# A change to a kernel

A Trainium2 kernel in raw Bass. Each change is traced through the code before it is run; then its result is given, and at the end why.

## The inputs

From the reference program:

~~~python
kernel_name = 'mk_conv_preact_d4_conv_nhwc256_0eda12'
~~~

The reference program's inputs, by name, type and shape:

~~~text
x: float32 [8, 32, 32, 256]
L0_conv_Wq: float32 [256, 256]
L0_conv_Wk: float32 [256, 256]
L0_conv_Wv: float32 [256, 256]
L0_conv_Wo: float32 [256, 256]
L0_conv_ln_g: float32 [32]
L0_conv_ln_b: float32 [32]
L1_conv_W_up: float32 [1024, 256]
L1_conv_conv_w: float32 [512, 1, 4]
L1_conv_conv_b: float32 [512]
L1_conv_Wq: float32 [128, 4, 4]
L1_conv_Wk: float32 [128, 4, 4]
L1_conv_Wv: float32 [128, 4, 4]
L1_conv_W_i: float32 [8, 1536]
L1_conv_b_i: float32 [8]
L1_conv_W_f: float32 [8, 1536]
L1_conv_b_f: float32 [8]
L1_conv_norm_w: float32 [512]
L1_conv_skip: float32 [512]
L1_conv_W_down: float32 [256, 512]
L2_conv_qkv_w: float32 [768, 256]
L2_conv_qkv_b: float32 [768]
L2_conv_proj_w: float32 [256, 256]
L2_conv_proj_b: float32 [256]
L2_conv_rpb: float32 [8, 13, 13]
L3_conv_w_qkv: float32 [768, 256]
L3_conv_w_qn: float32 [32]
L3_conv_w_kn: float32 [32]
L3_conv_w_wp: float32 [16, 256]
L3_conv_b_wp: float32 [16]
L3_conv_w_on: float32 [256]
L3_conv_w_out: float32 [256, 256]
~~~

## The kernel

This version passes the check below. Parts that the changes do not touch are left out, as marked.

~~~python
import concourse.bass as bass
from concourse import mybir
from contextlib import ExitStack
import numpy as np
F32 = mybir.dt.float32
BF16 = mybir.dt.bfloat16
ALU = mybir.AluOpType
ACT = mybir.ActivationFunctionType
AX = mybir.AxisListType
B, SIDE, C = 8, 32, 256
T = SIDE * SIDE
P = 128
NT = T // P
HALVES = C // P
ROWS = P // SIDE
NH = 8
HD = C // NH
BANK = 512
INNER = 512
DH = INNER // NH
# ... lines 21 to 23 left out
NEG = -1.0e30
MASKW = (2 * (NT - 1) * ROWS + ROWS) * SIDE
class Layer:
    def __init__(self, nc, ctx, tag):
        self.nc, self.ctx, self.tag, self.sems = nc, ctx, tag, []
        self.ps = ctx.enter_context(nc.psum_tensor(tag + "_psum", [P, 8 * BANK], F32))
    def sb(self, name, shape, dt=F32):
        return self.ctx.enter_context(self.nc.sbuf_tensor(self.tag + "_" + name, shape, dt))
    def sem(self, name):
        s = self.ctx.enter_context(self.nc.semaphore(self.tag + "_" + name))
        self.sems.append(s)
        return s
# ... lines 36 to 43 left out
        self.sem, self.n = sem, 0
# ... lines 45 to 50 left out
def shape_constants():
# ... lines 52 to 99 left out
    c["outside"] = np.tile(np.where(inside, 0.0, NEG), (1, STEP)).astype(f)
# ... lines 101 to 117 left out
def groupnorm(nc, L, g, x_in, xn, bank, b, load=None):
    with nc.Block() as block:
# ... lines 120 to 124 left out
        def _(dve):
# ... lines 126 to 135 left out
            nc.vector.tensor_tensor(g.mv[:, :, 1], g.mv[:, :, 1], g.sq[:, :], ALU.add).then_inc(g.chan, 1)
# ... lines 137 to 141 left out
            nc.vector.tensor_scalar(g.sq[:, :], g.sq[:, :], 0.0, 1e-5, ALU.max, ALU.add).then_inc(g.var, 1)
# ... lines 143 to 189 left out
class Split:
# ... lines 191 to 194 left out
    def __init__(self, L, parts=None):
# ... lines 196 to 201 left out
    def scalar(self, nc, act, qk, ready=None):
        for g in range(HALVES):
            if ready is not None:
                act.wait_ge(ready, HALVES + g + 1)
            for part in range(3):
                for side in range(2):
# ... lines 208 to 210 left out
                    nc.scalar.activation(self.parts[part][:, u, :], qk[:, u, :], ACT.Copy).then_inc(self.part_ready, 1)
# ... lines 212 to 254 left out
    def region(self, name):
        c0 = self.first + self.where(name)[0] * self.width
        return self.ps[:, c0:c0 + self.width]
# ... lines 258 to 271 left out
class Groups:
# ... lines 273 to 298 left out
    def combine(self, nc, dve, step):
# ... lines 300 to 305 left out
        nc.vector.tensor_tensor(self.mv[:, :, 1], self.mv[:, :, 1], self.sqm[:, :], ALU.add).then_inc(self.got_moments, 1)
# ... lines 307 to 312 left out
    def collect(self, nc, dve, ring, b):
# ... lines 314 to 316 left out
        nc.vector.tensor_scalar(self.negm[:, :], src[:, :, 0], -1.0, 0.0, ALU.mult,
                                ALU.add).then_inc(ring.took(("gn", b)), 1)
    def variance(self, nc, pool, step, ring, b):
# ... lines 320 to 322 left out
        nc.gpsimd.tensor_scalar(self.var[:, :], self.var[:, :], 0.0, 1e-5, ALU.max, ALU.add).then_inc(self.got_var, 1)
    def root(self, nc, act, b):
# ... lines 325 to 327 left out
        nc.scalar.activation(self.rstd[:, :], self.rstd[:, :], ACT.Exp, scale=-0.5).then_inc(self.got_root, 1)
    def apply(self, nc, pool, xn, b, hf, s=slice(0, T)):
        return nc.gpsimd.tensor_scalar(xn[:, hf, s], self.x(b)[:, hf, s], self.negm[:, hf:hf + 1], self.rstd[:, hf:hf + 1],
                                       ALU.add, ALU.mult)
TILE = 4
KEYS = TILE + WIN - 1
NKEY = KEYS * KEYS
BANDS = SIDE // TILE
STEP = 4
# ... lines 337 to 354 left out
def layer0(nc, A, x, y, added):
    with ExitStack() as ctx:
        L = Layer(nc, ctx, "l0")
        PS = L.ps
        ring = Ring(L, layer0_order(), 3, 0, T)
        vstep, pstep = Chain(L.sem("vstep")), Chain(L.sem("pstep"))
        wq = L.sb("wq", [P, HALVES, C])
# ... lines 362 to 368 left out
        ln_g = L.sb("ln_g", [P, 1])
        ln_b = L.sb("ln_b", [P, 1])
        ones = L.sb("ones", [P, HD])
# ... lines 372 to 378 stand in the diff
        probs = L.sb("probs", [P, 2, 4, BANK])
        sizes = L.sb("sizes", [P, 5, 4, BANK])
        O = L.sb("O", [P, HALVES, T])
# ... lines 382 to 386 left out
        xn_ready, sw_ready, rot_done = L.sem("xn_ready"), L.sem("sw_ready"), L.sem("rot_done")
        sized, weighed, summed = L.sem("sized"), L.sem("weighed"), L.sem("summed")
# ... lines 389 to 395 stand in the diff
            (wq[:, :, :], wview(A["L0_WqT"])), (wk[:, :, :], wview(A["L0_WkT"])),
            (wv[:, :, :], wview(A["L0_WvT"])), (wo[:, :, :], wview(A["L0_WoT"])),
# ... lines 398 to 401 left out
        with nc.Block() as block:
            @block.vector
            def _(dve):
                nc.vector.memset(ones[:, :], 1.0)
                heads = wv[:, :, :].rearrange("p k (h d) -> p k h d", d=HD)
                vstep(dve, nc.vector.tensor_reduce(wmean[:, :, :], heads, axis=AX.X, op=ALU.add))
                vstep(dve, nc.vector.tensor_scalar(wmean[:, :, :], wmean[:, :, :], 1.0 / HD, 0.0, ALU.mult, ALU.add))
                vstep(dve, nc.vector.tensor_tensor(heads, heads, wmean[:, :, :].unsqueeze(3).to_broadcast([P, HALVES, NH, HD]),
# ... lines 410 to 432 left out
        with nc.Block() as block:
            @block.sync
            def _(sp):
# ... lines 436 to 442 left out
                for b in range(B + 1):
                    if b > 0 and b + 1 < B:
# ... lines 445 to 457 stand in the diff
                    kind, H = name[0], name[1]
                    if kind == "gn":
# ... lines 460 to 463 left out
                    if kind in ("q", "k"):
                        pe.wait_ge(xn_ready, HALVES * (b + 1))
                        ring.may_fill(pe, name)
                        for n in range(2):
                            i = project(nc, out[:, n * BANK:(n + 1) * BANK], wq if kind == "q" else wk, xT[b % 2], g, n * BANK, (n + 1) * BANK)
# ... lines 469 to 548 left out
            def _(dve):
# ... lines 550 to 566 left out
                def variance(H):
                    name, g = ("var", H), H % HALVES
                    dve.wait_ge(den_ready, 2 * (H + 1))
                    for a in range(2):
                        half_full(name, a)
                        s = slice(a * BANK, (a + 1) * BANK)
                        i = nc.vector.scalar_tensor_tensor(D[:, g, s], D[:, g, s], 1e-5, ring.region(name)[:, s], ALU.mult, ALU.add)
                    i.then_inc(ring.took(name), 1)
                def normalise(H):
                    g = H % HALVES
                    dve.wait_ge(inv_ready, H + 1)
# ... lines 578 to 588 stand in the diff
                    s0 = (NT - 1 - J) * ROWS * SIDE + m * BANK
                    if N >= 2:
                        dve.wait_ge(weighed, N - 1)
# ... lines 592 to 626 left out
            def _(act):
                LN_SET = "natural_log_exp_and_others"
                def values(H):
                    name, g = ("v", H), H % HALVES
                    ring.is_full(act, name)
                    nc.scalar.activation(V[:, :, g * P:(g + 1) * P], ring.region(name).rearrange("p (t c) -> p t c", c=P),
                                         ACT.Copy).then_inc(ring.took(name), 1)
# ... lines 634 to 643 left out
                def copy_output(k):
# ... lines 645 to 648 left out
                    nc.scalar.activation(O[:, g, s], PS[:, 6 * BANK:7 * BANK], ACT.Copy).then_inc(o_copied, 1)
                def copy_sums(k):
                    g, s = halved(k)
                    act.wait_ge(summed, (k + 1) * PAIRS)
                    nc.scalar.activation(D[:, g, s], PS[:, 7 * BANK:8 * BANK], ACT.Copy).then_inc(d_copied, 1)
# ... lines 654 to 658 left out
                def inverse(H):
# ... lines 660 to 665 left out
                    nc.scalar.activation(D[:, g, :], D[:, g, :], ACT.Exp, scale=-0.5).then_inc(inv_ready, 1)
                def gelu(H):
# ... lines 668 to 671 left out
                    nc.scalar.activation(to, O[:, H % HALVES, :], ACT.Gelu, bias=ln_b[:, :], scale=ln_g[:, :]).then_inc(g_ready, 1)
# ... lines 673 to 704 left out
            def _(pool):
# ... lines 706 to 731 left out
                def add_pair(p):
                    pool.wait_ge(sized, 2 * p + 2)
                    nc.gpsimd.dma_start(sizes[:, slot(2 * p), :, :], sizes[:, slot(2 * p + 1), :, :],
                                        accum_op=ALU.add).then_inc(added[p % 3], 16)
# ... lines 736 to 778 left out
def layer1(nc, A, x, y, rows_c, rows_e):
    with ExitStack() as ctx:
        L = Layer(nc, ctx, "l1")
        PS = L.ps
        ring = Ring(L, layer1_order(), 3, 0, T)
        vstep, astep, pstep = Chain(L.sem("vstep")), Chain(L.sem("astep")), Chain(L.sem("pstep"))
        wup = L.sb("w_up", [P, HALVES, 2 * INNER])
        wq = L.sb("w_query", [P, IT, P])
# ... lines 787 to 806 left out
        res = [L.sb(f"res{s}", [P, HALVES, BANK]) for s in range(2)]
# ... lines 808 to 847 left out
        res_loaded, stored = [L.sem(f"res_loaded{s}") for s in range(2)], [L.sem(f"stored{s}") for s in range(2)]
        folded, wq_ready, consts_ready = L.sem("folded"), L.sem("wq_ready"), L.sem("consts_ready")
        first_loaded, rest_loaded = L.sem("first_loaded"), L.sem("rest_loaded")
# ... lines 851 to 867 left out
        with nc.Block() as block:
            @block.sync
            def _(sp):
# ... lines 871 to 877 left out
                def spread_e(N):
# ... lines 879 to 882 left out
                    for r in range(2):
                        src = rows_e[N // CHUNKS % 2].rearrange("(i r) n -> r i n", r=2)[r][:, chunk(N)].partition_broadcast(DH)
                        sp.dma_start(eb[r * DH:(r + 1) * DH, N % 2, :, :], src).then_inc(e_loaded[N % 2], 16)
# ... lines 886 to 889 left out
                def store(f):
                    ring.is_taken(sp, ("down", f))
                    b, hf = f // 2, f % 2
                    sp.dma_start(y[b, :, :, hf * BANK:(hf + 1) * BANK], res[f % 2][:, :, :]).then_inc(stored[f % 2], 16)
                def load_residual(f):
                    b, hf = f // 2, f % 2
                    if f >= 2:
                        sp.wait_ge(stored[f % 2], 16 * (f // 2))
                    sp.dma_start(res[f % 2][:, :, :], x[b, :, :, hf * BANK:(hf + 1) * BANK]).then_inc(res_loaded[f % 2], 16)
                load(0)
                sp.dma_start(wup[:, :, :], ktiles(A["L1_WupT"], HALVES)).then_inc(first_loaded, 16)
                sp.dma_start(back[:, :, :, :].rearrange("p s i n -> p (s i n)"), A["L1_qkvT"]).then_inc(rest_loaded, 16)
                sp.dma_start(gw[:, :, :, :].rearrange("p s i n -> p (s i n)"), A["L1_gate_w"]).then_inc(rest_loaded, 16)
                sp.dma_start(wv[:, :, :].rearrange("p i n -> p (i n)"), A["L1_v"]).then_inc(rest_loaded, 16)
                sp.dma_start(wdn[:, :, :], ktiles(A["L1_WdownT"], IT)).then_inc(rest_loaded, 16)
                sp.dma_start(ident[:, :], A["ident"]).then_inc(rest_loaded, 16)
                sp.wait_ge(folded, 1)
# ... lines 907 to 940 left out
                for s in range(2):
                    sp.wait_ge(stored[s], 16 * UNITS // 2)
            @block.tensor
            def _(pe):
# ... lines 945 to 1034 left out
                def weigh(N):
# ... lines 1036 to 1044 left out
                    if not first(N):
                        pe.wait_ge(qw_ready, links(N))
                        pe.wait_ge(state_ready, links(N))
                        for h in range(NH):
                            r, i = (h % 2) * DH, h // 2
                            m = nc.tensor.matmul(out[r:r + DH, i * P:(i + 1) * P], state[r:r + DH, i, 0:DH],
                                                 qw[r:r + DH, N % 2, i, :], start=False, stop=(i == IT - 1))
                    m.then_inc(pv_done, 1)
                def sums(N):
# ... lines 1054 to 1057 left out
                    if N < LAST:
                        for r in range(2):
# ... lines 1060 to 1062 left out
                            if r == 0 and not first(N):
                                for i in range(IT):
                                    nc.tensor.matmul(out[32 * i:32 * i + 2, den], state[:, i, DH:D2], qw[:, N % 2, i, :],
                                                     start=False, stop=False)
                        if not last(N):
                            for h in range(NH):
                                r, i = (h % 2) * DH, h // 2
                                m = nc.tensor.matmul(out[r:r + DH, i * D2:(i + 1) * D2], kg[:, N % 2, h * DH:(h + 1) * DH],
# ... lines 1071 to 1077 left out
                def fold():
                    G = 2 * NH
                    pe.wait_ge(rest_loaded, 272)
                    for i in range(IT):
                        c0 = 6 * BANK + i * G
                        nc.tensor.matmul(PS[:, c0:c0 + G], back[:, 0, i, :], gw[:, 0, i, :], start=True, stop=False)
                        nc.tensor.matmul(PS[:, c0:c0 + G], back[:, 1, i, :], gw[:, 1, i, :], start=False, stop=True)
                    for i in range(IT):
                        c0 = 6 * BANK + (IT + i) * G
                        nc.tensor.matmul(PS[:, c0:c0 + G], back[:, 2, i, :], gw[:, 2, i, :], start=True, stop=True)
                    for i in range(IT):
                        m = nc.tensor.matmul(PS[:, 7 * BANK + i * P:7 * BANK + (i + 1) * P], back[:, 0, i, :], back[:, 1, i, :],
                                             start=True, stop=True)
                    m.then_inc(folded, 1)
# ... lines 1092 to 1104 stand in the diff
                        sums(N)
                    if 0 <= N + 1 < LAST:
                        scores(N + 1)
                        tokens(N + 1)
            @block.vector
            def _(dve):
# ... lines 1111 to 1118 left out
                def tokens(N):
                    u, t, name = N // CHUNKS, N % CHUNKS, ("xv", N)
                    ring.is_full(dve, name)
                    out = ring.region(name).rearrange("p (k h d) -> p k h d", k=2, d=DH)
                    if not last(N):
                        g = vals[:, u % 2, (2 * t + 1) * NH:(2 * t + 2) * NH]
                        nc.vector.tensor_tensor(kg[:, N % 2, :].rearrange("p (h d) -> p h d", d=DH), out[:, 0, :, :],
                                                g.unsqueeze(2).to_broadcast([P, NH, DH]), ALU.mult)
                    nc.vector.tensor_copy(v1[:, N % 2, :, 0:DH], out[:, 1, :, :]).then_inc(ring.took(name), 1)
# ... lines 1128 to 1174 left out
                def sums(N):
# ... lines 1176 to 1178 left out
                    if N < LAST:
                        if not last(N):
# ... lines 1181 to 1183 left out
                            else:
# ... lines 1185 to 1187 left out
                                nc.vector.tensor_tensor(state[:, :, :], faded[:, :, :], U, ALU.add).then_inc(state_ready, 1)
# ... lines 1189 to 1201 left out
                def variance(f):
                    ring.is_taken(dve, ("ud", 4 * (f + 1)))
                    dve.wait_ge(n_ready, f + 1)
                    nc.vector.scalar_tensor_tensor(VR[f % 2][:, :], NR[f % 2][:, :], 1.0e36, VR[f % 2][:, :], ALU.min,
                                                   ALU.add).then_inc(var_ready, 1)
                def scale(f):
# ... lines 1208 to 1213 left out
                def skip(f):
                    for i in range(IT):
                        ring.is_taken(dve, ("r", f, i // 2))
                        o = O[f % 2][:, i, :]
                        nc.vector.scalar_tensor_tensor(o, xa[f % 3][:, i, :], cols[:, 1, i:i + 1], o, ALU.mult,
                                                       ALU.add).then_inc(skipped, 1)
# ... lines 1220 to 1226 left out
                def residual(f):
                    name = ("down", f)
                    ring.is_full(dve, name)
                    dve.wait_ge(res_loaded[f % 2], 16 * (f // 2 + 1))
# ... lines 1231 to 1237 stand in the diff
                    nc.vector.memset(xm[0][:, :, 0:TAPS - 1], 0.0)
                    nc.vector.memset(wg[:, :, :], 0.0)
                    vstep(dve, nc.vector.memset(v1[:, :, :, :], 0.0))
                    for r in range(2):
                        nc.vector.memset(v1[:, :, :, :].rearrange("p s (i r) d -> p s i r d", r=2)[:, :, :, r, DH + r], 1.0)
                    dve.wait_ge(rest_loaded, 272)
                    heads = wv[:, :, :].rearrange("p i (r d) -> p i r d", r=2)
# ... lines 1245 to 1250 stand in the diff
                    dve.wait_ge(consts_ready, 1)
                conv_steps = 0
                for u, t in layer1_steps():
# ... lines 1254 to 1266 left out
                    if t == 2 and 0 <= f < UNITS:
                        scale(f)
                    if t == 3:
                        if 0 <= f < UNITS:
                            skip(f)
                            gate(f)
# ... lines 1273 to 1278 stand in the diff
                        sums(N)
                    if t == 0 and 0 <= f < UNITS:
                        variance(f)
            @block.scalar
            def _(act):
                def decay(N):
# ... lines 1285 to 1288 left out
                    for h in range(NH):
                        c0 = 2 * t * NH + h
                        i = nc.scalar.activation(E[:, N % 3, h, :], E[:, N % 3, h, :], ACT.Exp, scale=-1.0,
                                                 bias=vals[:, u % 2, c0:c0 + 1])
                    i.then_inc(exp_ready, 1)
                def token_values(n):
# ... lines 1295 to 1301 left out
                    nc.scalar.activation(to[:, :, 0, :], src[:, :, 0, :], ACT.Copy)
                    nc.scalar.activation(to[:, :, 1, :], src[:, :, 1, :], ACT.Exp)
                    nc.scalar.activation(vals[:, n % 2, NV:], ring.region(name)[:, NV:NV + IT * CHUNKS], ACT.Exp).then_inc(ring.took(name), 1)
                def up(n, p):
# ... lines 1306 to 1309 left out
                    nc.scalar.activation(xm[n % 2][:, 2 * p:2 * p + 2, TAPS - 1:], ring.region(name).rearrange("p (i n) -> p i n", i=2),
                                         ACT.Copy).then_inc(xm_ready, 1)
                    for a in range(2):
# ... lines 1313 to 1315 left out
                        m = nc.scalar.activation(xa[n % 3][:, i, :], ring.region(name)[:, a * BANK:(a + 1) * BANK], ACT.Identity,
                                                 bias=cols[:, 0, i:i + 1], scale=conv_w[:, i, TAPS - 1:TAPS])
# ... lines 1318 to 1332 left out
                def deviation(f):
                    ring.is_taken(act, ("ud", 4 * f + 3))
                    nc.scalar.activation(NR[f % 2][:, :], NR[f % 2][:, :], ACT.Square, bias=eps[:, :], scale=ROOT_EPS).then_inc(n_ready, 1)
                def inverse(f):
                    act.wait_ge(var_ready, f + 1)
                    astep(act, nc.scalar.activation(VR[f % 2][:, :], VR[f % 2][:, :], ACT.Ln))
                    nc.scalar.activation(VR[f % 2][:, :], VR[f % 2][:, :], ACT.Exp, scale=-0.5).then_inc(rs_ready, 1)
# ... lines 1340 to 1351 left out
                def row_exps(n):
                    act.wait_ge(args_ready, n + 1)
                    nc.scalar.activation(R4[:, :], R4[:, :], ACT.Exp, scale=-1.0).then_inc(e_ready, 1)
                    nc.scalar.activation(R1[n % 2][:, :], R1[n % 2][:, :], ACT.Exp, scale=-1.0).then_inc(m_ready, 1)
                def copy_queries(n, p):
# ... lines 1357 to 1361 left out
                    nc.scalar.activation(qq[n % 2][:, 2 * p:2 * p + 2, :].rearrange("p i n -> p (i n)"), ring.region(name),
                                         ACT.Copy).then_inc(ring.took(name), 1)
                def copy_out(N):
# ... lines 1365 to 1368 left out
                    bank = PS[:, (6 + N % 2) * BANK:(7 + N % 2) * BANK].rearrange("p (i n) -> p i n", n=P)
                    nc.scalar.activation(sq[:, N % 2, :, :], bank, ACT.Square).then_inc(squared, 1)
                    nc.scalar.activation(O[u % 2][:, :, chunk(N)], bank, ACT.Copy).then_inc(o_copied, 1)
                act.dma_start(norm.group_mean[:, :], A["group_mean"]).then_inc(first_loaded, 16)
                for dst, src in ((causal[:, :], A["causal"]), (gate_pick[:, :, :].rearrange("p s n -> p (s n)"), A["gate_pick"]),
# ... lines 1374 to 1378 left out
                    act.dma_start(dst, src).then_inc(rest_loaded, 16)
                LN_SET = "natural_log_exp_and_others"
                nc.scalar.preload_act_table_set(LN_SET)
                for u, t in layer1_steps():
# ... lines 1383 to 1396 left out
                        copy_queries(n, 1)
                    if t == 2 and 0 <= n < UNITS:
                        token_values(n)
                        row_exps(n)
                    if t == 3:
# ... lines 1402 to 1407 stand in the diff
                        copy_out(N)
                    if t == 0 and 0 <= f < UNITS:
# ... lines 1410 to 1420 stand in the diff
                    pool.wait_ge(c_loaded[N % 3], 16 * (N // 3 + 1))
                    e = E[:, N % 3, :, :]
                    nc.gpsimd.tensor_tensor(e, e, causal[:, :].unsqueeze(1).to_broadcast([P, NH, P]), ALU.subtract).then_inc(arg_ready, 1)
                def row_args(n):
# ... lines 1425 to 1438 left out
                    nc.gpsimd.tensor_tensor(R1[s][:, :], R1[s][:, :], R3[:, :], ALU.add).then_inc(args_ready, 1)
# ... lines 1440 to 1448 left out
                for u, t in layer1_steps():
# ... lines 1450 to 1457 left out
                    if t == 1:
                        if 0 <= n < UNITS:
                            row_args(n)
                        if b is not None:
                            apply(b)
                            if u == -2:
                                pool.wait_ge(consts_ready, 1)
# ... lines 1465 to 1472 left out
class Tiles:
# ... lines 1474 to 1495 left out
    def scores(self, nc, pe, N, add=None):
# ... lines 1497 to 1536 left out
    def add_and_low(self, nc, dve, N, adds, gain):
# ... lines 1538 to 1540 left out
        for i in range(STEP):
            c0 = N % 2 * BANK + i * NKEY
            nc.vector.tensor_tensor_reduce(out=self.logits[:, N % 4, i, :], in0=self.ps[:, c0:c0 + NKEY], in1=adds(N, i),
                                           scale=-gain, scalar=3.0e38, op0=ALU.add, op1=ALU.min,
# ... lines 1545 to 1560 left out
    def scale(self, nc, pool, N):
# ... lines 1562 to 1596 left out
def layer2(nc, A, x, y, vimg):
    with ExitStack() as ctx:
        L = Layer(nc, ctx, "l2")
        PS = L.ps
        ring = Ring(L, layer2_order(), 2, 6 * BANK, BANK)
# ... lines 1602 to 1616 left out
        stored = L.sem("stored")
        first_loaded, rest_loaded, bias_ready, q_cleared = (L.sem(n) for n in ("first_loaded", "rest_loaded", "bias_ready", "q_cleared"))
        with nc.Block() as block:
            @block.sync
            def _(sp):
# ... lines 1622 to 1627 left out
                def store(b, half):
# ... lines 1629 to 1631 left out
                    sp.dma_start(y[b, :, :, s], norm.x(b)[:, :, s]).then_inc(stored, 16)
                load(0)
                sp.dma_start(wqkv[:, :, :], A["L2_WqkvT"].rearrange("(k p) n -> p k n", k=HALVES)).then_inc(first_loaded, 16)
                sp.dma_start(wo[:, :, :], A["L2_WprojT"].rearrange("(k p) n -> p k n", k=HALVES)).then_inc(rest_loaded, 16)
                sp.dma_start(bias[:, :, :].rearrange("p k n -> p (k n)"), A["L2_bias"]).then_inc(rest_loaded, 16)
                sp.dma_start(window[:, :, :].rearrange("p k n -> p (k n)"), A["window"]).then_inc(rest_loaded, 16)
# ... lines 1638 to 1644 left out
                for b in range(B):
                    for n in range(STEPS):
                        if n == 5 and b > 0:
                            store(b - 1, 1)
                            if b + 2 < B:
                                sp.wait_ge(stored, 32 * b)
# ... lines 1651 to 1660 left out
                sp.wait_ge(stored, 32 * B)
            @block.tensor
            def _(pe):
# ... lines 1664 to 1690 left out
                pe.wait_ge(first_loaded, 32)
# ... lines 1692 to 1698 left out
                pe.wait_ge(rest_loaded, 96)
# ... lines 1700 to 1731 left out
            def _(dve):
                def to_image(b, u):
# ... lines 1734 to 1736 left out
                    nc.vector.tensor_scalar(keys[b % 2][:, g, half * BANK:(half + 1) * BANK], ring.region(name),
                                            qkv_b[:, HALVES + g:HALVES + g + 1], None, ALU.add).then_inc(ring.took(name), 1)
                def residual(b, half, m):
# ... lines 1740 to 1742 left out
                    nc.vector.scalar_tensor_tensor(norm.x(b)[:, m, s], ring.region(name), proj_b[:, m:m + 1],
                                                   norm.x(b)[:, m, s], ALU.add, ALU.add).then_inc(ring.took(name), 1)
# ... lines 1745 to 1749 left out
                dve.wait_ge(rest_loaded, 96)
                nc.vector.tensor_scalar(qkv_b[:, 0:HALVES], qkv_b[:, 0:HALVES], HD ** -0.5, None, ALU.mult).then_inc(bias_ready, 1)
# ... lines 1752 to 1775 left out
            def _(act):
# ... lines 1777 to 1785 left out
                def values(b, j):
# ... lines 1787 to 1790 left out
                    nc.scalar.activation(vs[:, 2 * j:2 * j + 2, :].rearrange("p t c -> p (t c)"), ring.region(name),
                                         ACT.Copy).then_inc(ring.took(name), 1)
# ... lines 1793 to 1800 left out
                act.dma_start(norm.group_mean[:, :], A["group_mean"]).then_inc(first_loaded, 16)
                act.dma_start(w.ident[:, :], A["ident"]).then_inc(rest_loaded, 16)
                act.dma_start(qkv_b[:, :], A["L2_qkv_b"]).then_inc(rest_loaded, 16)
                act.dma_start(proj_b[:, :], A["L2_proj_b"]).then_inc(rest_loaded, 16)
# ... lines 1805 to 1809 left out
                act.wait_ge(q_cleared, 1)
# ... lines 1811 to 1830 left out
            def _(pool):
                def apply(b, j):
                    norm.apply(nc, pool, xn, b, j % 2, slice(j // 2 * BANK, (j // 2 + 1) * BANK)).then_inc(xn_ready, 1)
                nc.gpsimd.memset(w.q[:, :, :, :], 0.0).then_inc(q_cleared, 1)
                pool.wait_ge(q_cleared, 1)
# ... lines 1836 to 1854 left out
SOFTS = 10
GAIN = 10000.0 / 2
# ... lines 1857 to 1871 left out
    of = b - 1 if unit[0] == "out" else b + 1
# ... lines 1873 to 1890 left out
def layer3(nc, A, x, out, vimg):
    with ExitStack() as ctx:
        L = Layer(nc, ctx, "l3")
        PS = L.ps
        order = layer3_order()
        ring = Ring(L, order, 2, 6 * BANK, BANK)
# ... lines 1897 to 1902 left out
        b_wp = L.sb("b_wp", [P, 1])
        w_on = L.sb("w_on", [P, HALVES])
        w_qk = L.sb("w_qk", [P, 2])
# ... lines 1906 to 1908 left out
        outside = L.sb("outside", [P, STEP * NKEY], BF16)
        pick = L.sb("pick", [P, 64], BF16)
# ... lines 1911 to 1921 left out
        osq = L.sb("O_square", [P, HALVES, BANK])
        orec = L.sb("O_rec", [P, BANK])
        soft = L.sb("soft", [P, SOFTS, STEP * NKEY])
# ... lines 1925 to 1937 left out
        stored, cleared = L.sem("stored"), L.sem("cleared")
        first_loaded, rest_loaded, keys_cleared, consts_ready, q_cleared = (L.sem(n) for n in (
# ... lines 1940 to 1942 left out
        with nc.Block() as block:
            @block.sync
            def _(sp):
# ... lines 1946 to 1961 left out
                def store(b, half):
                    sp.wait_ge(added, 4 * b + 2 * half + 2)
                    s = slice(half * BANK, (half + 1) * BANK)
                    sp.dma_start(out[b, :, :, s], norm.x(b)[:, :, s]).then_inc(stored, 16)
# ... lines 1966 to 1968 left out
                sp.dma_start(wqkv[:, :, :], in_halves(A["L3_WqkvT"])).then_inc(first_loaded, 16)
                sp.dma_start(wo[:, :, :], in_halves(A["L3_WoutT"])).then_inc(rest_loaded, 16)
                sp.wait_ge(keys_cleared, 1)
                for s in range(2):
                    zeros = keys[1][:, :, :].rearrange("p g n -> p (g n)")
                    sp.dma_start(vimg[s].rearrange("n c -> (n c)").rearrange("(p n) -> p n", p=P), zeros).then_inc(cleared, 16)
# ... lines 1975 to 1978 left out
                sp.wait_ge(cleared, 32)
# ... lines 1980 to 1984 left out
                for b in range(B + 1):
                    for n in range(STEPS):
# ... lines 1987 to 1998 left out
                        if n == 10 and 0 < b < B - 2:
                            sp.wait_ge(stored, 32 * b)
                            load(b + 2)
                sp.wait_ge(stored, 32 * B)
            @block.tensor
            def _(pe):
# ... lines 2005 to 2060 left out
                def out_mean(b, half):
                    name = ("om", b, half)
                    pe.wait_ge(o_squared, 4 * b + 2 * half + 2)
                    ring.may_fill(pe, name)
# ... lines 2065 to 2077 stand in the diff
                    mean(0, j)
                for N in range(B * STEPS + 10):
                    b, n = step_of(N)
                    if b < B:
# ... lines 2082 to 2085 left out
                        w.scores(nc, pe, N, (pick[:, :], outside[:, :]))
# ... lines 2087 to 2110 left out
            def _(dve):
                def silu(name):
                    kind, b = name[0], name[1]
                    if kind == "wp":
# ... lines 2115 to 2118 left out
                        nc.vector.tensor_scalar(wp_in[:, half, :], ring.region(name)[:, 0:P], b_wp[:, 0:1], None,
                                                ALU.add).then_inc(ring.took(name), 1)
# ... lines 2121 to 2145 left out
                    nc.vector.scalar_tensor_tensor(to, t, 1.0, src, ALU.add, ALU.mult).then_inc(ring.took(name), 1)
                    if kind == "out":
# ... lines 2148 to 2150 left out
                        nc.vector.scalar_tensor_tensor(norm.x(b)[:, m, s], osq[:, m, :], 0.5, norm.x(b)[:, m, s], ALU.mult,
                                                       ALU.add).then_inc(added, 1)
                def wp_silu(b, half):
                    dve.wait_ge(wp_tanh, 2 * b + half + 1)
                    nc.vector.scalar_tensor_tensor(wp_in[:, half, :], rec[:, half, 0:P], 1.0, wp_in[:, half, :], ALU.add,
                                                   ALU.mult).then_inc(wp_mult, 1)
                def scale_key(b, u):
# ... lines 2158 to 2161 left out
                    nc.vector.scalar_tensor_tensor(k, k, w_qk[:, 0:1], rec[:, (u + 2) % 4, :].rearrange("p (r c) -> p r c", c=SIDE),
                                                   ALU.mult, ALU.mult).then_inc(k_done, 1)
                def finish(b, half, g):
# ... lines 2165 to 2170 left out
                    nc.vector.tensor_tensor(OT[:, g, s], OT[:, g, s], VT[:, H % 3, g, :], ALU.add).then_inc(z_ready, 1)
                def scale_query(b, j):
# ... lines 2173 to 2177 left out
                    for a in range(4):
                        r = slice(a * HD, (a + 1) * HD)
# ... lines 2180 to 2183 left out
                def adds(N, i):
                    return soft[:, N % SOFTS, i * NKEY:(i + 1) * NKEY]
                nc.vector.memset(keys[1][:, :, :], 0.0).then_inc(keys_cleared, 1)
                nc.vector.memset(eps4[:, :], 4e-6)
                nc.vector.memset(all_mean[:, :], 1.0 / C)
                nc.vector.memset(keys[0][:, :, :], 0.0)
# ... lines 2190 to 2203 stand in the diff
                            silu(unit_name(u, -1))
# ... lines 2205 to 2210 stand in the diff
                    else:
                        scale_query(0, j)
                for N in range(B * STEPS + 10):
                    b, n = step_of(N)
                    if b < B:
                        dve.wait_ge(soft_ready, N + 1)
                        w.add_and_low(nc, dve, N, adds, GAIN)
# ... lines 2218 to 2246 left out
            def _(act):
                def tanh_of(name):
                    kind, b = name[0], name[1]
                    if kind == "wp":
# ... lines 2251 to 2255 left out
                        nc.scalar.activation(rec[:, half, 0:P], wp_in[:, half, :], ACT.Tanh, scale=0.5).then_inc(wp_tanh, 1)
# ... lines 2257 to 2261 left out
                    nc.scalar.activation(tanh[:, at % 2, :], ring.region(name), ACT.Tanh, scale=0.5).then_inc(t_ready, 1)
                def wp_sigmoid(b, half):
                    act.wait_ge(wp_mult, 2 * b + half + 1)
                    nc.scalar.activation(wp_out[:, half, :, :].rearrange("p q t -> p t q"),
                                         wp_in[:, half, :].rearrange("p (t q) -> p t q", q=16), ACT.Tanh,
                                         scale=0.25).then_inc(wp_ready, 1)
                def soften(M):
                    act.wait_ge(arg_ready, M + 1)
                    nc.scalar.activation(soft[:, M % SOFTS, :], soft[:, M % SOFTS, :], ACT.Tanh).then_inc(soft_ready, 1)
# ... lines 2271 to 2285 left out
                def root_of_mean(b, j):
# ... lines 2287 to 2299 left out
                    nc.scalar.activation(rec[:, j % 4, :], rec[:, j % 4, :], ACT.Exp, scale=-0.5).then_inc(r_ready, 1)
                def copy_values(b, half, g):
# ... lines 2302 to 2306 left out
                    nc.scalar.activation(VT[:, H % 3, g, :], ring.region(name), ACT.Copy, scale=0.5).then_inc(ring.took(name), 1)
                def copy_out(b, half):
# ... lines 2309 to 2315 left out
                    for g in range(HALVES):
                        bank = PS[:, (4 + g) * BANK:(5 + g) * BANK]
                        nc.scalar.activation(OT[:, g, s], bank, ACT.Copy).then_inc(w.o_copied, 1)
                    for g in range(HALVES):
                        act.wait_ge(w.o_copied, 2 * H + g + 1)
                        nc.scalar.activation(osq[:, g, :], OT[:, g, s], ACT.Square).then_inc(o_squared, 1)
                def root_of_out(b, half):
# ... lines 2323 to 2326 left out
                        act.wait_ge(z_ready, 2 * H)
                    nc.scalar.activation(orec[:, :], ring.region(name), ACT.Ln, bias=eps4[:, :]).then_inc(ring.took(name), 1)
                    ring.is_taken(act, name)
# ... lines 2330 to 2336 stand in the diff
                act.dma_start(dist[:, :], A["dist"]).then_inc(rest_loaded, 16)
                act.dma_start(head_mean[:, :], A["head_mean"]).then_inc(rest_loaded, 16)
                act.dma_start(w.ident[:, :], A["ident"]).then_inc(rest_loaded, 16)
# ... lines 2340 to 2346 stand in the diff
                        if u[0] != "out":
                            tanh_of(unit_name(u, -1))
# ... lines 2349 to 2354 stand in the diff
                for j in range(9):
                    if j < 8:
                        squares(0, j)
# ... lines 2358 to 2402 left out
            def _(pool):
# ... lines 2404 to 2427 left out
                nc.gpsimd.memset(w.q[:, :, :, :], 0.0).then_inc(q_cleared, 1)
                pool.wait_ge(q_cleared, 1)
# ... lines 2430 to 2432 left out
                pool.wait_ge(consts_ready, 1)
# ... lines 2434 to 2462 left out
def kernel(**inputs):
# ... lines 2464 to 2505 left out
    arrays["L3_b_wp"] = _np.tile(_np.pad(i["L3_conv_b_wp"], (0, 32 - 2 * NH)), 4)[:, None]
# ... lines 2507 to 2510 left out
    A = {k: nc.dram_tensor(k, v.shape, _mybir.dt.from_np(v.dtype), kind="ExternalInput").ap() for k, v in arrays.items()}
# ... lines 2512 to 2514 left out
~~~

## The check

Each version is built for the chip and then run in the instruction-level simulator with its race detector on. The run must end, and the outputs must be finite and agree with the reference within bounds. A version can fail by a data race, a semaphore race, a deadlock, NaN or inf, wrong values, a read of memory that it has not written, or a refusal by the build. The simulator fills memory that was never written with NaN and refuses most reads of bytes that still belong to an earlier tile.

## Change 1, to the kernel above

~~~diff
--- before.py
+++ after.py
@@ -372,7 +372,7 @@
         wmean = L.sb("wv_mean", [P, HALVES, NH])
         xT = [L.sb(f"xT{s}", [P, HALVES, T]) for s in range(2)]
         norm = Groups(L, xT)
-        res = L.sb("res", [P, T])
+        res = [L.sb(f"res{s}", [P, T]) for s in range(2)]
         qk = L.sb("qk", [P, HALVES, 2, T])
         sw = L.sb("swapped", [P, 2, T])
         V = L.sb("V", [P, NT, C])
@@ -389,7 +389,7 @@
         o_copied, d_copied, den_ready = L.sem("o_copied"), L.sem("d_copied"), L.sem("den_ready")
         squared, log_ready, inv_ready, y_ready, g_ready = (L.sem(n) for n in (
             "squared", "log_ready", "inv_ready", "y_ready", "g_ready"))
-        res_loaded, stored = L.sem("res_loaded"), L.sem("stored")
+        res_loaded, stored = ([L.sem(f"{n}{s}") for s in range(2)] for n in ("res_loaded", "stored"))
         def wview(w):
             return w.rearrange("(k p) n -> p k n", p=P)
         load_all(nc, L, [
@@ -445,13 +445,14 @@
                         ring.is_full(sp, ("v", 2 * b - 1))
                         load(b + 1)
                     for m in range(HALVES if b > 0 else 0):
-                        k = HALVES * (b - 1) + m
-                        if k > 0:
-                            sp.wait_ge(stored, 16 * k)
-                        sp.dma_start(res[:, :], x[b - 1, :, m, :]).then_inc(res_loaded, 16)
+                        if b > 1:
+                            sp.wait_ge(stored[m], 16 * (b - 1))
+                        sp.dma_start(res[m][:, :], x[b - 1, :, m, :]).then_inc(res_loaded[m], 16)
+                    for m in range(HALVES if b > 0 else 0):
                         ring.is_taken(sp, ("out", b - 1, m))
-                        sp.dma_start(y[b - 1, :, m, :], res[:, :]).then_inc(stored, 16)
-                sp.wait_ge(stored, 16 * HALVES * B)
+                        sp.dma_start(y[b - 1, :, m, :], res[m][:, :]).then_inc(stored[m], 16)
+                for m in range(HALVES):
+                    sp.wait_ge(stored[m], 16 * B)
             @block.tensor
             def _(pe):
                 def fill(name):
@@ -578,11 +579,11 @@
                     nc.vector.tensor_tensor(O[:, g, :], O[:, g, :], D[:, g, :], ALU.mult).then_inc(y_ready, 1)
                 def residual(b, m):
                     name = ("out", b, m)
-                    dve.wait_ge(res_loaded, 16 * (HALVES * b + m + 1))
+                    dve.wait_ge(res_loaded[m], 16 * (b + 1))
                     for a in range(2):
                         half_full(name, a)
                         s = slice(a * BANK, (a + 1) * BANK)
-                        i = nc.vector.tensor_tensor(res[:, s], res[:, s], ring.region(name)[:, s], ALU.add)
+                        i = nc.vector.tensor_tensor(res[m][:, s], res[m][:, s], ring.region(name)[:, s], ALU.add)
                     i.then_inc(ring.took(name), 1)
                 def weight(H, n):
                     N, g, m, J = quad(H, n)
@@ -1092,13 +1093,13 @@
                 pe.wait_ge(first_loaded, 32)
                 for u, t in layer1_steps():
                     N = u * CHUNKS + t
-                    if u == -2 and t == 1:
-                        fold()
                     if u == -1 and t == 0:
                         pe.wait_ge(wq_ready, 1)
                         pe.wait_ge(consts_ready, 1)
                     for name in layer1_fill(u, t):
                         fill(name)
+                    if u == -2 and t == 3:
+                        fold()
                     if 0 <= N < LAST:
                         weigh(N)
                     if 0 <= N <= LAST:
@@ -1231,7 +1232,6 @@
                     nc.vector.tensor_tensor(res[f % 2][:, :, :], res[f % 2][:, :, :],
                                             ring.region(name).rearrange("p (m n) -> p m n", m=HALVES), ALU.add).then_inc(ring.took(name), 1)
                 def constants():
-                    G = 2 * NH
                     nc.vector.memset(eps[:, :], ROOT_EPS * 1e-6)
                     nc.vector.memset(ones[:, :], 1.0)
                     nc.vector.memset(ends[:, :, :], 0.0)
@@ -1245,6 +1245,8 @@
                     vstep(dve, nc.vector.tensor_reduce(wmean[:, :, :], heads, axis=AX.X, op=ALU.add))
                     vstep(dve, nc.vector.tensor_scalar(wmean[:, :, :], wmean[:, :, :], 1.0 / DH, 0.0, ALU.mult, ALU.add))
                     nc.vector.tensor_tensor(heads, heads, wmean[:, :, :].unsqueeze(3).to_broadcast([P, IT, 2, DH]), ALU.subtract)
+                def gate_weights():
+                    G = 2 * NH
                     dve.wait_ge(folded, 1)
                     nc.vector.tensor_copy(wg[:, :, 0:G], PS[:, 6 * BANK:6 * BANK + 2 * IT * G].rearrange(
                         "p (i n) -> p i n", n=G)).then_inc(consts_ready, 1)
@@ -1273,6 +1275,8 @@
                         if 0 <= p < UNITS:
                             conv_steps = convolve(p, 0, conv_steps)
                             conv_steps = convolve(p, 1, conv_steps)
+                        if u == -2:
+                            gate_weights()
                         if 0 <= f < UNITS:
                             residual(f)
                     if 0 <= N <= LAST:
@@ -1402,6 +1406,11 @@
                         if 0 <= p < UNITS:
                             up(p, 0)
                             up(p, 1)
+                        if u == -2:
+                            act.wait_ge(folded, 1)
+                            nc.scalar.activation(wq[:, :, :].rearrange("p i n -> p (i n)"), PS[:, 7 * BANK:8 * BANK], ACT.Copy,
+                                                 scale=DH ** -0.5).then_inc(wq_ready, 1)
+                            act.wait_ge(consts_ready, 1)
                         if 0 <= N + 1 < LAST:
                             decay(N + 1)
                     if 0 <= N < LAST:
@@ -1410,11 +1419,6 @@
                         inverse(f)
                     if t == 1 and u % 2 == 0 and u // 2 + 1 < B:
                         norm.root(nc, act, u // 2 + 1)
-                        if u == -2:
-                            act.wait_ge(folded, 1)
-                            nc.scalar.activation(wq[:, :, :].rearrange("p i n -> p (i n)"), PS[:, 7 * BANK:8 * BANK], ACT.Copy,
-                                                 scale=DH ** -0.5).then_inc(wq_ready, 1)
-                            act.wait_ge(consts_ready, 1)
             @block.gpsimd
             def _(pool):
                 def mask(N):
@@ -2065,13 +2069,13 @@
                     for g in range(HALVES):
                         i = nc.tensor.matmul(ring.region(name), all_mean[:, :], osq[:, g, :], start=(g == 0), stop=(g == 1))
                     i.then_inc(ring.filled(name), 1)
-                pe.wait_ge(first_loaded, 48)
+                pe.wait_ge(first_loaded, 64)
                 norm.average(nc, pe, ring, 0)
                 for n in range(4, 11):
                     for u in layer3_units(n):
                         if u[0] != "out":
                             unit(unit_name(u, -1))
-                pe.wait_ge(rest_loaded, 144)
+                pe.wait_ge(rest_loaded, 128)
                 pe.wait_ge(consts_ready, 1)
                 pe.wait_ge(q_cleared, 1)
                 for j in range(8):
@@ -2190,14 +2194,7 @@
                 vstep(dve, nc.vector.memset(outside[:, :], 0.0))
                 norm.moments(nc, dve, vstep, 0)
                 norm.collect(nc, dve, ring, 0)
-                dve.wait_ge(rest_loaded, 144)
-                nc.vector.tensor_copy(outside[0:16, :], soft[0:16, 0, :])
-                nc.vector.tensor_copy(pick[:, :], osq[:, 0, 0:64])
-                nc.vector.scalar_tensor_tensor(w_qk[:, 0:1], w_qk[:, 0:1], HD ** -0.5 / GAIN, w_qk[:, 1:2], ALU.mult,
-                                               ALU.mult).then_inc(consts_ready, 1)
-                dve.wait_ge(consts_ready, 1)
-                dve.wait_ge(q_cleared, 1)
-                dve.wait_ge(cleared, 32)
+                dve.wait_ge(first_loaded, 64)
                 for n in range(4, 11):
                     for u in layer3_units(n):
                         if u[0] != "out":
@@ -2205,6 +2202,14 @@
                     if n == 4:
                         wp_silu(0, 0)
                         wp_silu(0, 1)
+                        dve.wait_ge(rest_loaded, 128)
+                        nc.vector.tensor_copy(outside[0:16, :], soft[0:16, 0, :])
+                        nc.vector.tensor_copy(pick[:, :], osq[:, 0, 0:64])
+                        nc.vector.scalar_tensor_tensor(w_qk[:, 0:1], w_qk[:, 0:1], HD ** -0.5 / GAIN, w_qk[:, 1:2], ALU.mult,
+                                                       ALU.mult).then_inc(consts_ready, 1)
+                        dve.wait_ge(consts_ready, 1)
+                        dve.wait_ge(q_cleared, 1)
+                        dve.wait_ge(cleared, 32)
                 for j in range(8):
                     if MEANS[j][0] == "k":
                         scale_key(0, number_of(j))
@@ -2330,7 +2335,7 @@
                     nc.scalar.activation(orec[:, :], orec[:, :], ACT.Exp, scale=-0.5).then_inc(or_ready, 1)
                 act.dma_start(norm.group_mean[:, :], A["group_mean"]).then_inc(first_loaded, 16)
                 act.dma_start(wwp[:, :, :], A["L3_WwpT"].rearrange("(k p) n -> p k n", k=HALVES)).then_inc(first_loaded, 16)
-                act.dma_start(b_wp[:, :], A["L3_b_wp"]).then_inc(rest_loaded, 16)
+                act.dma_start(b_wp[:, :], A["L3_b_wp"]).then_inc(first_loaded, 16)
                 act.dma_start(soft[0:16, 0, :], A["outside"]).then_inc(rest_loaded, 16)
                 act.dma_start(osq[:, 0, 0:64], A["pick"]).then_inc(rest_loaded, 16)
                 act.dma_start(w_qk[:, :], A["L3_w_qk"]).then_inc(rest_loaded, 16)
@@ -2340,7 +2345,6 @@
                 act.dma_start(w_on[:, :], A["L3_w_on"]).then_inc(rest_loaded, 16)
                 nc.scalar.preload_act_table_set("natural_log_exp_and_others")
                 norm.root(nc, act, 0)
-                act.wait_ge(consts_ready, 1)
                 nc.scalar.preload_act_table_set("exp_and_others")
                 for n in range(4, 11):
                     for u in layer3_units(n):
@@ -2349,6 +2353,7 @@
                     if n == 4:
                         wp_sigmoid(0, 0)
                         wp_sigmoid(0, 1)
+                act.wait_ge(consts_ready, 1)
                 for M in range(5):
                     soften(M)
                 nc.scalar.preload_act_table_set("natural_log_exp_and_others")
~~~

### Trace

1. Hunks, in order.
   - Layer 0 `res` becomes two `[P, T]` tiles, and `res_loaded` and `stored` become two semaphores each.
   - Layer 0 sync loop issues both loads, then both stores. The DVE `residual` is indexed by m.
   - Layer 1 PE: `fold()` moves from (u=-2, t=1), before the fills, to (u=-2, t=3), after them. It uses PSUM banks 6 and 7.
   - Layer 1 DVE: the `folded` wait and the `wg` copy leave `constants()` for `gate_weights()` at (u=-2, t=3).
   - Layer 1 ACT: the `folded` wait, the `wq` copy and the `consts_ready` wait move from t=1 to t=3, after `up(p, 0)` and `up(p, 1)`.
   - Layer 3: `b_wp` counts on `first_loaded` (48 to 64) and `rest_loaded` drops 144 to 128. The DVE constants and ACT's `consts_ready` wait come later.

2. Layer 0 residual. At b=1 both loads go out with no wait, since each `res[m]` is fresh. At b=2, `sp.wait_ge(stored[m], 16 * (b - 1))` waits for 16, the one store of batch 0 on that m. At b=8 it waits for 112, seven stores. The DVE waits `res_loaded[m]` at 16*(b+1): 16 for batch 0, 128 for batch 7. The next load on m follows the full count of the previous store, so only one DMA is in flight per semaphore. The Trainium skill's DMA page asks for exactly one semaphore per in-flight slot. The final wait of 16*8=128 on each m matches eight stores.

3. Could issuing both loads before waiting for `("out", b-1, 0)` block? The load on m=1 waits only for the store of batch b-2, issued one trip earlier and released by an earlier `is_taken`. That closes without a cycle. The extra tile is 4096 bytes per partition; several layer 0 tiles are in omitted lines, so the total cannot be formed. The semaphore names are distinct: `res_loaded0`, `res_loaded1`, `stored0`, `stored1`.

4. Layer 3 counts. `first_loaded` receives wqkv, group_mean, wwp and now b_wp: 4*16=64, matching both waits. `rest_loaded` keeps wo on sync plus outside, pick, w_qk, dist, head_mean, ident and w_on on ACT: 8*16=128, also a match. The DVE reader of `b_wp`, the `silu` of kind "wp", comes after `dve.wait_ge(first_loaded, 64)`.

5. Layer 3 staging. Can `soft[0:16, 0, :]` or `osq[:, 0, 0:64]` be overwritten before the late copies? The printed `osq` writers serve the output path, and "out" units are skipped in the prologue. ACT's `soften` follows its `consts_ready` wait. The Pool line `pool.wait_ge(consts_ready, 1)` stands ahead of its main work. The DVE copies run before `consts_ready`, so the staging holds.

6. Layer 3 deadlock. The DVE now needs the n=4 units before it raises `consts_ready`. Those units need PE, which needs normalised data from Pool. Three Pool lines before its `consts_ready` wait are omitted; a `variance` and a loop of `apply` fit there, but that cannot be confirmed. ACT no longer waits before `tanh_of`. The `cleared` wait depends on sync after `keys_cleared`, raised early by the DVE. No cycle appears in printed lines.

7. Layer 1 PSUM. The ring is `Ring(L, layer1_order(), 3, 0, T)`: three slots of 1024 columns, banks 0 to 5. Fold writes banks 6 and 7. Other printed users of those banks run for N at least 0, while (u=-2, t=3) has negative N. The readers `gate_weights` (bank 6) and the `wq` copy (bank 7) wait for `folded`. PE waits for `wq_ready` and `consts_ready` at (u=-1, t=0), before reusing the banks. This closes.

8. Layer 1 deadlock. PE fills its t=3 names, then folds. ACT consumes `up(0, 0)` and `up(0, 1)`, then waits for `folded`. The DVE convolves and then waits for `folded`. Pool waits for `consts_ready` at t=1, but after `apply(b)`, so `xn` for the first units is already issued. Nothing printed makes `convolve` need Pool. No cycle is shown.

9. What did the removed ACT waits protect? The old ACT code at (u=-2, t=1) had `act.wait_ge(folded, 1)`, and PE raised that only after `pe.wait_ge(rest_loaded, 272)`. ACT therefore inherited all 17 constant loads before t=3. Now `up` runs first. It reads `bias=cols[:, 0, i:i + 1], scale=conv_w[:, i, TAPS - 1:TAPS]`. Who writes those? `first_loaded` has only 32 for PE, wup and group_mean. The sync queue's `rest_loaded` list has qkvT, gw, v, Wdown and ident, so the other 12 come from ACT's list, partly omitted. `cols` and `conv_w` most likely belong there.

10. Is `up(0, ...)` really at u=-2? `scores(0)` is issued at (u=-1, t=3), the queries use `wq`, for which PE waits at (u=-1, t=0), and `convolve` sits at t=3. Unit 0 must be convolved before its queries, hence at u=-2. So p=0 there, and `up(0, 0)` precedes the new `folded` wait.

11. Does another chain order those loads before `up`? ACT issued the DMAs itself, but issue order is not completion order; the DMA page states that only the full semaphore count shows landing. `up` is full after PE, which waits `first_loaded` at 32 and follows Pool `apply`, which needs ACT `root` and DVE `collect`. The DVE does wait `rest_loaded` at 272 inside `constants()`. If that call preceded `collect`, the chain would cover ACT. The call is in omitted lines. The sibling code puts its first-unit work after the norm step: ACT had it after `norm.root`, Pool has it after `apply(b)`. The same placement on the DVE leaves `collect` free of `rest_loaded`.

12. The omitted body lines of `up` are unchanged. They needed no `rest_loaded` wait in the earlier version, because `folded` came before. A wait there would be redundant in the old code, though possible.

13. Remaining reads. `eps` is first read by ACT in `deviation`, after the new `consts_ready` wait. `wg` and the normalised `wv` are used by PE only after `consts_ready` at u=-1. The DVE convolution follows `constants()`, with its own 272 wait.

14. Forecast: layers 0 and 3 appear balanced. The weak point is ACT's reads of `cols` and `conv_w` at (u=-2, t=3), which lost the only printed order on ACT against the DMAs that fill them. Unless the DVE's `constants()` precedes `collect`, a data race between those loads and `up` is expected first. A hidden order through the DVE would make it pass.

Verdict before the run: it fails with a data race (chance of passing: 45 in 100).

### Result

The version failed with a data race.

~~~text
RaceCondition: Single-core race (core 0)
READ(l1_cols) without proper synchronization with prior op WRITE(l1_cols) that updates l1_rest_loaded to 256, but this READ only waited on l1_rest_loaded >= 0. The prior op is SDMA packets on HWDGE queue of Activation (qActDynamicHW) engines 0,1,2,3,4,5,6,7,8,9,10,11,12,13,14,15 (#16 on engine 0).
Prior Instruction I-16969 : ACT DMACopy out=[dt.float32@l1_cols_set:[[8, 128], [1, 8]]] in=[dt.float32@L1_cols_set:[[8, 128], [1, 8]]] queue=qActDynamicHW mode=Copy oob_is_err=True cce_op=AluOpType.bypass single_packet=False ant_dge_precooked=True  update:S[l1_rest_loaded]+=16
Current Instruction I-16978 : ACT Activation out=[dt.float32@l1_x_act0_set:[[2048, 128], [1, 512]]] in=[dt.float32@l1_psum_set+1024:[[4096, 128], [1, 512]], dt.float32@l1_cols_set:[[8, 128], [1, 1]], dt.float32@l1_conv_w_set+3:[[16, 128], [1, 1]], 0] func=ActivationFunctionType.Identity 
~~~

## Trying a fix

Step 9 found it. The unsynchronised READ of `l1_cols` is `up(0, ...)`'s Identity activation, I-16978, with `l1_rest_loaded >= 0`; I-16969 is the ACT-issued load raising that semaphore to 256. ACT needs the full 272 before its first `up`, which also covers `conv_w`.

~~~diff
--- before.py
+++ after.py
@@ -1405,4 +1405,6 @@
                     if t == 3:
                         if 0 <= p < UNITS:
+                            if p == 0:
+                                act.wait_ge(rest_loaded, 272)
                             up(p, 0)
                             up(p, 1)
~~~

The wait puts all 17 constant loads, 17*16=272, before ACT's first read of `cols` and `conv_w`, and later reads follow it in ACT's order. The loads are issued by then and wait for nothing from `up`, so no cycle is added, and `fold()` keeps its late place. The remaining risk is the later fold: if `back` or `gw` shares storage with something written by `up` or `convolve`, which left-out lines would decide, a hidden second fault would show. Chance of passing: 83 in 100.

The patched version passed the check.

The run confirms that a full count of 272 before the first `up` closes the reported race and adds no deadlock; the patched version was not run on a chip. The patch cures the fault. It gives up overlap of that `up` with loads that it does not read, such as `wv`; counting the `cols` and `conv_w` loads on `first_loaded`, with the counts of both semaphores changed to match, is another place; that was not run. That `conv_w` counts on `rest_loaded` rests on a left-out line.

## Why change 1 failed

The Trainium skill's DMA page decides the case: only the full semaphore count shows that data has landed, and the issuing engine's own order does not. Before the change, `act.wait_ge(folded, 1)` at u=-2, t=1 protected the reads in `up`, since PE raises `folded` only behind its own full-count wait. A chip has the same missing order and could read stale `cols`.

The trace in hindsight. Step 9 decided it, with the DMA page's rule applied in step 11. Step 9's "most likely belong there" was a guess about a partly omitted list; the message confirms it for `cols` only. Steps 10 to 12 also rested on left-out lines: the place of `up(0, ...)`, the call of `constants()`, and the body of `up`. The result settles that no wait in `up` and no chain through the DVE covered the read. Where `constants()` is called stays unprinted. The counts 64 and 128 hold when recounted from the printed loads; 17 is 272/16, since ACT's load list is partly left out. Step 6's doubt about omitted Pool lines did not stop the patched version, which passed with `fold()` still late and the hunks of layers 0 and 3 in place; no run tested those hunks alone.

To carry over. When a wait on a semaphore such as `folded` is moved later on an engine, list the work, such as constant loads, which that engine had been ordered after only through it. Check that each access now ahead of it is still ordered: for a load, by a wait for the full DMA count on that engine, or by a wait on a semaphore raised behind such a wait elsewhere.
